# Fusion attention: clip stage removed from the row normalisation pipeline, with its buffer and semaphore

A Trainium2 kernel in raw Bass, reviewed for correctness before it was run.

## The reference

~~~python
import numpy as np
import jax
import jax.numpy as jnp
def _softmax(x, axis=-1):
    return jax.nn.softmax(x, axis=axis)
def _gelu(x):
    return jax.nn.gelu(x, approximate=True)
def _silu(x):
    return jax.nn.silu(x)
def _sigmoid(x):
    return jax.nn.sigmoid(x)
def _layernorm(x, axis=-1, eps=1e-05):
    m = jnp.mean(x, axis=axis, keepdims=True)
    v = jnp.var(x, axis=axis, keepdims=True)
    return (x - m) / jnp.sqrt(v + eps)
def _scatter_add(tgt, idx, src, axis=0):
    return tgt.at[idx].add(src)
def _segment_sum(src, seg, n):
    return jax.ops.segment_sum(src, seg, n)
kernel_name = 'mk_early_fusion_embed_d1_tok_img256_r4_4e968b'
def setup_inputs(seed: int=0):
    np.random.seed(seed)
    _w = jnp.asarray
    def _rec_inputs():
        import jax
        import jax.numpy as jnp
        _rk = jax.random.key(seed)
        x = -0.00040386 + 0.999972 * jax.random.normal(jax.random.fold_in(_rk, 1), (64, 128, 64, 3), jnp.float32)
        x_txt = jax.random.randint(jax.random.fold_in(_rk, 51), (64, 77), 0, 100, jnp.int32)
        return (x, x_txt)
    x, x_txt = _rec_inputs()
    def _L0_tok_setup():
        import jax, jax.numpy as jnp
        import numpy as np
        B, T, J, LAT = (128, 128, 64, 64)
        EPS = 1e-05
        def layernorm(x, g, b):
            m = jnp.mean(x, axis=-1, keepdims=True)
            v = jnp.var(x, axis=-1, keepdims=True)
            return (x - m) * jax.lax.rsqrt(v + EPS) * g + b
        def conv2d(x, w, b, pad):
            y = jax.lax.conv_general_dilated(x, w, window_strides=(1, 1), padding=pad, dimension_numbers=('NCHW', 'OIHW', 'NCHW'))
            return y + b[None, :, None, None]
        key = jax.random.key(seed)
        ks = jax.random.split(key, 10)
        s = 0.02
        return {'x': jax.random.normal(ks[0], (B, T, J, 3), dtype=jnp.float32), 'ln0_g': jnp.ones((J * 3,), jnp.float32), 'ln0_b': jnp.zeros((J * 3,), jnp.float32), 'ln1_g': jnp.ones((J * 2,), jnp.float32), 'ln1_b': jnp.zeros((J * 2,), jnp.float32), 'conv1_w': jax.random.normal(ks[1], (T, T, 5, 3), jnp.float32) * s, 'conv1_b': jnp.zeros((T,), jnp.float32), 'conv2_w': jax.random.normal(ks[2], (T, T, 5, 2), jnp.float32) * s, 'conv2_b': jnp.zeros((T,), jnp.float32), 'conv3_w': jax.random.normal(ks[3], (2 * T, T, 5, 2), jnp.float32) * s, 'conv3_b': jnp.zeros((2 * T,), jnp.float32), 'out_w': jax.random.normal(ks[4], (2 * J, LAT), jnp.float32) * s, 'out_b': jnp.zeros((LAT,), jnp.float32)}
    _L0_tok_all = _L0_tok_setup()
    _L0_tok_in = {k: v for k, v in _L0_tok_all.items() if k in ('ln0_g', 'ln0_b', 'ln1_g', 'ln1_b', 'conv1_w', 'conv1_b', 'conv2_w', 'conv2_b', 'conv3_w', 'conv3_b', 'out_w', 'out_b')}
    del _L0_tok_all
    def _L0_txt_setup():
        import math
        import jax, jax.numpy as jnp
        import numpy as np
        L, H, D, F, V, S = (4, 8, 64, 256, 100, 512)
        DH = D // H
        EPS = 1e-05
        def positional_encoding(seq_len, d):
            pos = jnp.arange(seq_len, dtype=jnp.float32)[:, None]
            div = jnp.exp(jnp.arange(0, d, 2, dtype=jnp.float32) * (-math.log(10000.0) / d))
            pe = jnp.zeros((seq_len, d), dtype=jnp.float32)
            pe = pe.at[:, 0::2].set(jnp.sin(pos * div))
            pe = pe.at[:, 1::2].set(jnp.cos(pos * div))
            return pe
        def layer_norm(x, g, b):
            mu = jnp.mean(x, axis=-1, keepdims=True)
            var = jnp.mean(jnp.square(x - mu), axis=-1, keepdims=True)
            return (x - mu) * jax.lax.rsqrt(var + EPS) * g + b
        key = jax.random.key(seed)
        ks = jax.random.split(key, 16)
        tokens = jax.random.randint(ks[0], (4, S), 0, V)
        emb = jax.random.normal(ks[1], (V, D), jnp.float32) * 0.02
        emb = emb.at[0].set(0.0)
        def w(k, shape):
            fan = shape[-2] + shape[-1]
            return jax.random.uniform(k, shape, jnp.float32, -1.0, 1.0) * math.sqrt(6.0 / fan)
        return dict(tokens=tokens, emb=emb, Wq=w(ks[2], (L, D, D)), bq=jnp.zeros((L, D)), Wv=w(ks[3], (L, D, D)), bv=jnp.zeros((L, D)), Wo=w(ks[4], (L, D, D)), bo=jnp.zeros((L, D)), W1=w(ks[5], (L, D, F)), b1=jnp.zeros((L, F)), W2=w(ks[6], (L, F, D)), b2=jnp.zeros((L, D)), ln1_g=jnp.ones((L, D)), ln1_b=jnp.zeros((L, D)), ln2_g=jnp.ones((L, D)), ln2_b=jnp.zeros((L, D)), fin_g=jnp.ones((D,)), fin_b=jnp.zeros((D,)))
    _L0_txt_all = _L0_txt_setup()
    _L0_txt_in = {k: v for k, v in _L0_txt_all.items() if k in ('emb', 'Wq', 'bq', 'Wv', 'bv', 'Wo', 'bo', 'W1', 'b1', 'W2', 'b2', 'ln1_g', 'ln1_b', 'ln2_g', 'ln2_b', 'fin_g', 'fin_b')}
    del _L0_txt_all
    def _L0_attn_setup():
        import jax, jax.numpy as jnp
        import numpy as np
        DIM = 64
        HEADS = 4
        HEAD_DIM = DIM // HEADS
        SCALE = HEAD_DIM ** (-0.5)
        key = jax.random.key(seed)
        ks = jax.random.split(key, 9)
        B, N, C = (2, 1024, DIM)
        x = jax.random.normal(ks[0], (B, N, C), dtype=jnp.float32)
        lim = np.sqrt(6.0 / (C + C)).astype(np.float32)
        def w(k):
            return jax.random.uniform(k, (C, C), dtype=jnp.float32, minval=-lim, maxval=lim)
        return {'x': x, 'Wq': w(ks[1]), 'bq': jnp.zeros((C,), jnp.float32), 'Wk': w(ks[2]), 'bk': jnp.zeros((C,), jnp.float32), 'Wv': w(ks[3]), 'bv': jnp.zeros((C,), jnp.float32), 'Wo': w(ks[4]), 'bo': jnp.zeros((C,), jnp.float32)}
    _L0_attn_all = _L0_attn_setup()
    _L0_attn_in = {k: v for k, v in _L0_attn_all.items() if k in ('Wq', 'bq', 'Wk', 'bk', 'Wv', 'bv', 'Wo', 'bo')}
    del _L0_attn_all
    def _L0_ffn_setup():
        import jax, jax.numpy as jnp
        import numpy as np
        C = 64
        HID = 256
        E = 8
        TEMP = 1.0
        key = jax.random.key(seed)
        ks = jax.random.split(key, 7)
        x = jax.random.normal(ks[0], (8, 4096, C), dtype=jnp.float32)
        W1 = jax.random.normal(ks[1], (C, HID), dtype=jnp.float32) * 0.02
        b1 = jnp.zeros((HID,), dtype=jnp.float32)
        Wg = jax.random.normal(ks[2], (HID, E), dtype=jnp.float32) * 0.02
        bg = jnp.zeros((E,), dtype=jnp.float32)
        Wd = jax.random.normal(ks[3], (E, HID, C), dtype=jnp.float32) * 0.02
        bd = jnp.zeros((E, C), dtype=jnp.float32)
        return {'x': x, 'W1': W1, 'b1': b1, 'Wg': Wg, 'bg': bg, 'Wd': Wd, 'bd': bd}
    _L0_ffn_all = _L0_ffn_setup()
    _L0_ffn_in = {k: v for k, v in _L0_ffn_all.items() if k in ('W1', 'b1', 'Wg', 'bg', 'Wd', 'bd')}
    del _L0_ffn_all
    return {'x': x, 'x_txt': x_txt, 'L0_tok_ln0_g': _L0_tok_in['ln0_g'], 'L0_tok_ln0_b': _L0_tok_in['ln0_b'], 'L0_tok_ln1_g': _L0_tok_in['ln1_g'], 'L0_tok_ln1_b': _L0_tok_in['ln1_b'], 'L0_tok_conv1_w': _L0_tok_in['conv1_w'], 'L0_tok_conv1_b': _L0_tok_in['conv1_b'], 'L0_tok_conv2_w': _L0_tok_in['conv2_w'], 'L0_tok_conv2_b': _L0_tok_in['conv2_b'], 'L0_tok_conv3_w': _L0_tok_in['conv3_w'], 'L0_tok_conv3_b': _L0_tok_in['conv3_b'], 'L0_tok_out_w': _L0_tok_in['out_w'], 'L0_tok_out_b': _L0_tok_in['out_b'], 'L0_txt_emb': _L0_txt_in['emb'], 'L0_txt_Wq': _L0_txt_in['Wq'], 'L0_txt_bq': _L0_txt_in['bq'], 'L0_txt_Wv': _L0_txt_in['Wv'], 'L0_txt_bv': _L0_txt_in['bv'], 'L0_txt_Wo': _L0_txt_in['Wo'], 'L0_txt_bo': _L0_txt_in['bo'], 'L0_txt_W1': _L0_txt_in['W1'], 'L0_txt_b1': _L0_txt_in['b1'], 'L0_txt_W2': _L0_txt_in['W2'], 'L0_txt_b2': _L0_txt_in['b2'], 'L0_txt_ln1_g': _L0_txt_in['ln1_g'], 'L0_txt_ln1_b': _L0_txt_in['ln1_b'], 'L0_txt_ln2_g': _L0_txt_in['ln2_g'], 'L0_txt_ln2_b': _L0_txt_in['ln2_b'], 'L0_txt_fin_g': _L0_txt_in['fin_g'], 'L0_txt_fin_b': _L0_txt_in['fin_b'], 'L0_attn_Wq': _L0_attn_in['Wq'], 'L0_attn_bq': _L0_attn_in['bq'], 'L0_attn_Wk': _L0_attn_in['Wk'], 'L0_attn_bk': _L0_attn_in['bk'], 'L0_attn_Wv': _L0_attn_in['Wv'], 'L0_attn_bv': _L0_attn_in['bv'], 'L0_attn_Wo': _L0_attn_in['Wo'], 'L0_attn_bo': _L0_attn_in['bo'], 'L0_ffn_W1': _L0_ffn_in['W1'], 'L0_ffn_b1': _L0_ffn_in['b1'], 'L0_ffn_Wg': _L0_ffn_in['Wg'], 'L0_ffn_bg': _L0_ffn_in['bg'], 'L0_ffn_Wd': _L0_ffn_in['Wd'], 'L0_ffn_bd': _L0_ffn_in['bd']}
def reference(x, x_txt, L0_tok_ln0_g, L0_tok_ln0_b, L0_tok_ln1_g, L0_tok_ln1_b, L0_tok_conv1_w, L0_tok_conv1_b, L0_tok_conv2_w, L0_tok_conv2_b, L0_tok_conv3_w, L0_tok_conv3_b, L0_tok_out_w, L0_tok_out_b, L0_txt_emb, L0_txt_Wq, L0_txt_bq, L0_txt_Wv, L0_txt_bv, L0_txt_Wo, L0_txt_bo, L0_txt_W1, L0_txt_b1, L0_txt_W2, L0_txt_b2, L0_txt_ln1_g, L0_txt_ln1_b, L0_txt_ln2_g, L0_txt_ln2_b, L0_txt_fin_g, L0_txt_fin_b, L0_attn_Wq, L0_attn_bq, L0_attn_Wk, L0_attn_bk, L0_attn_Wv, L0_attn_bv, L0_attn_Wo, L0_attn_bo, L0_ffn_W1, L0_ffn_b1, L0_ffn_Wg, L0_ffn_bg, L0_ffn_Wd, L0_ffn_bd):
    import jax
    import jax.numpy as jnp
    def _L0_tok_ref(x, ln0_g, ln0_b, ln1_g, ln1_b, conv1_w, conv1_b, conv2_w, conv2_b, conv3_w, conv3_b, out_w, out_b):
        import jax, jax.numpy as jnp
        import numpy as np
        B, T, J, LAT = (128, 128, 64, 64)
        EPS = 1e-05
        def layernorm(x, g, b):
            m = jnp.mean(x, axis=-1, keepdims=True)
            v = jnp.var(x, axis=-1, keepdims=True)
            return (x - m) * jax.lax.rsqrt(v + EPS) * g + b
        def conv2d(x, w, b, pad):
            y = jax.lax.conv_general_dilated(x, w, window_strides=(1, 1), padding=pad, dimension_numbers=('NCHW', 'OIHW', 'NCHW'))
            return y + b[None, :, None, None]
        b, t, j, d = x.shape
        h = layernorm(x.reshape(b, t, j * 3), ln0_g, ln0_b).reshape(b, t, j, 3)
        h = jax.nn.relu(conv2d(h, conv1_w, conv1_b, ((2, 2), (1, 1))))
        h = layernorm(h.reshape(b, t, j * 3), ln0_g, ln0_b).reshape(b, t, j, 3)
        h = jax.nn.relu(conv2d(h, conv2_w, conv2_b, ((2, 2), (0, 0))))
        h = layernorm(h.reshape(b, t, j * 2), ln1_g, ln1_b).reshape(b, t, j, 2)
        h = jax.nn.relu(conv2d(h, conv3_w, conv3_b, ((2, 2), (0, 0))))
        h = h.reshape(b, 2 * t, j)
        res = jnp.concatenate([h[:, :t, :], h[:, t:, :]], axis=2)
        res = layernorm(res, ln1_g, ln1_b)
        return res @ out_w + out_b
    def _L0_txt_ref(tokens, emb, Wq, bq, Wv, bv, Wo, bo, W1, b1, W2, b2, ln1_g, ln1_b, ln2_g, ln2_b, fin_g, fin_b):
        import math
        import jax, jax.numpy as jnp
        import numpy as np
        L, H, D, F, V, S = (4, 8, 64, 256, 100, 512)
        DH = D // H
        EPS = 1e-05
        def positional_encoding(seq_len, d):
            pos = jnp.arange(seq_len, dtype=jnp.float32)[:, None]
            div = jnp.exp(jnp.arange(0, d, 2, dtype=jnp.float32) * (-math.log(10000.0) / d))
            pe = jnp.zeros((seq_len, d), dtype=jnp.float32)
            pe = pe.at[:, 0::2].set(jnp.sin(pos * div))
            pe = pe.at[:, 1::2].set(jnp.cos(pos * div))
            return pe
        def layer_norm(x, g, b):
            mu = jnp.mean(x, axis=-1, keepdims=True)
            var = jnp.mean(jnp.square(x - mu), axis=-1, keepdims=True)
            return (x - mu) * jax.lax.rsqrt(var + EPS) * g + b
        B, Sq = tokens.shape
        x = emb[tokens] + positional_encoding(Sq, D)[None]
        scale = 1.0 / math.sqrt(DH)
        for i in range(L):
            q = (x @ Wq[i] + bq[i]).reshape(B, Sq, H, DH).transpose(0, 2, 1, 3)
            k = (x @ Wv[i] + bv[i]).reshape(B, Sq, H, DH).transpose(0, 2, 1, 3)
            v = (x @ Wv[i] + bv[i]).reshape(B, Sq, H, DH).transpose(0, 2, 1, 3)
            scores = jnp.einsum('bhqd,bhkd->bhqk', q, k) * scale
            attn = jax.nn.softmax(scores, axis=-1)
            o = jnp.einsum('bhqk,bhkd->bhqd', attn, v)
            o = o.transpose(0, 2, 1, 3).reshape(B, Sq, D)
            y = o @ Wo[i] + bo[i]
            x = x + layer_norm(y, ln1_g[i], ln1_b[i])
            h = jax.nn.gelu(x @ W1[i] + b1[i], approximate=False)
            y = h @ W2[i] + b2[i]
            x = x + layer_norm(y, ln2_g[i], ln2_b[i])
        return layer_norm(x, fin_g, fin_b)
    def _L0_attn_ref(x, Wq, bq, Wk, bk, Wv, bv, Wo, bo):
        import jax, jax.numpy as jnp
        import numpy as np
        DIM = 64
        HEADS = 4
        HEAD_DIM = DIM // HEADS
        SCALE = HEAD_DIM ** (-0.5)
        B, N, C = x.shape
        x = jnp.clip(x, -10000.0, 10000.0)
        def heads(t):
            return t.reshape(B, N, HEADS, HEAD_DIM).transpose(0, 2, 1, 3)
        q = heads((x @ Wq.T + bq).astype(jnp.float32))
        k = heads((x @ Wk.T + bk).astype(jnp.float32))
        v = heads((x @ Wv.T + bv).astype(jnp.float32))
        attn = jnp.einsum('bhnd,bhmd->bhnm', q, k) * SCALE
        attn = jax.nn.softmax(attn, axis=-1)
        out = jnp.einsum('bhnm,bhmd->bhnd', attn, v)
        out = out.transpose(0, 2, 1, 3).reshape(B, N, C)
        out = out.astype(jnp.bfloat16).astype(jnp.float32)
        return out @ Wo.T + bo
    def _L0_ffn_ref(x, W1, b1, Wg, bg, Wd, bd):
        import jax, jax.numpy as jnp
        import numpy as np
        C = 64
        HID = 256
        E = 8
        TEMP = 1.0
        orig_shape = x.shape
        xf = x.reshape(-1, orig_shape[-1])
        H = jax.nn.gelu(xf @ W1 + b1, approximate=False)
        probs = jax.nn.softmax((H @ Wg + bg) / TEMP, axis=-1)
        assign = jnp.argmax(probs, axis=-1)
        out = jnp.zeros_like(xf)
        for e in range(Wd.shape[0]):
            y = H @ Wd[e] + bd[e]
            sel = (assign == e)[:, None]
            out = out + jnp.where(sel, probs[:, e:e + 1] * y, 0.0)
        return out.reshape(orig_shape)
    h = _L0_tok_ref(x, L0_tok_ln0_g, L0_tok_ln0_b, L0_tok_ln1_g, L0_tok_ln1_b, L0_tok_conv1_w, L0_tok_conv1_b, L0_tok_conv2_w, L0_tok_conv2_b, L0_tok_conv3_w, L0_tok_conv3_b, L0_tok_out_w, L0_tok_out_b)
    h = jnp.concatenate([h, _L0_txt_ref(x_txt, L0_txt_emb, L0_txt_Wq, L0_txt_bq, L0_txt_Wv, L0_txt_bv, L0_txt_Wo, L0_txt_bo, L0_txt_W1, L0_txt_b1, L0_txt_W2, L0_txt_b2, L0_txt_ln1_g, L0_txt_ln1_b, L0_txt_ln2_g, L0_txt_ln2_b, L0_txt_fin_g, L0_txt_fin_b)], axis=1)
    h = h + _L0_attn_ref(_layernorm(h, axis=-1), L0_attn_Wq, L0_attn_bq, L0_attn_Wk, L0_attn_bk, L0_attn_Wv, L0_attn_bv, L0_attn_Wo, L0_attn_bo)
    h = h + _L0_ffn_ref(_layernorm(h, axis=-1), L0_ffn_W1, L0_ffn_b1, L0_ffn_Wg, L0_ffn_bg, L0_ffn_Wd, L0_ffn_bd)
    return h
_drawn_inputs = setup_inputs
def setup_inputs(seed=0):
    import zlib
    import numpy as np
    out = dict(_drawn_inputs(seed))
    spreads = {'L0_tok_ln0_g': (1.0, 0.2),
     'L0_tok_ln0_b': (0.0, 0.1),
     'L0_tok_ln1_g': (1.0, 0.2),
     'L0_tok_ln1_b': (0.0, 0.1),
     'L0_tok_conv1_b': (0.0, 0.1),
     'L0_tok_conv2_b': (0.0, 0.282),
     'L0_tok_conv3_b': (0.0, 0.1),
     'L0_tok_out_b': (0.0, 0.1),
     'L0_txt_bq': (0.0, 0.8),
     'L0_txt_bv': (0.0, 0.1),
     'L0_txt_bo': (0.0, 0.1),
     'L0_txt_b1': (0.0, 0.1),
     'L0_txt_b2': (0.0, 0.1),
     'L0_txt_ln1_g': (1.0, 0.2),
     'L0_txt_ln1_b': (0.0, 0.1),
     'L0_txt_ln2_g': (1.0, 0.2),
     'L0_txt_ln2_b': (0.0, 0.1),
     'L0_txt_fin_g': (1.0, 0.2),
     'L0_txt_fin_b': (0.0, 0.1),
     'L0_attn_bq': (0.0, 0.436),
     'L0_attn_bk': (0.0, 0.8),
     'L0_attn_bv': (0.0, 0.1),
     'L0_attn_bo': (0.0, 0.1),
     'L0_ffn_b1': (0.0, 0.8),
     'L0_ffn_bg': (0.0, 0.35),
     'L0_ffn_bd': (0.0, 0.529)}
    factors = {'L0_txt_emb': 6.778, 'L0_ffn_W1': 8.0, 'L0_ffn_Wg': 8.0, 'L0_ffn_Wd': 8.0}
    for name, (base, spread) in spreads.items():
        noise = np.random.default_rng([zlib.crc32(name.encode()), seed]).standard_normal(out[name].shape)
        drawn = base * np.exp(spread * noise) if base else spread * noise
        out[name] = jnp.asarray(drawn.astype(out[name].dtype))
    for name, factor in factors.items():
        out[name] = (out[name] * factor).astype(out[name].dtype)
    return out
~~~

## The kernel before

This version passed the check below.

Parts that the change does not touch are left out, as marked.

~~~python
from contextlib import ExitStack
import numpy as np
import concourse.bass as bass
from concourse import mybir
F32 = mybir.dt.float32
F32R = mybir.dt.float32r
BF16 = mybir.dt.bfloat16
I32 = mybir.dt.int32
ALU = mybir.AluOpType
ACT = mybir.ActivationFunctionType
AX = mybir.AxisListType
P = 128
EPS = 1e-5
B = 64
T, J, LAT = 128, 64, 64
QUAD = 4
JP = J + 4
class Count:
    def __init__(self, base):
        self.base, self.k = base, 0
    def up(self, by=1):
        self.k += by
        return self.base + self.k
class Program:
# ... lines 25 to 27 left out
    def sb(self, name, shape, dtype=F32):
        return self.ctx.enter_context(self.nc.sbuf_tensor(name, shape, dtype))
    def psum(self, ctx, name, shape, dtype=F32):
        return ctx.enter_context(self.nc.psum_tensor(name, shape, dtype))
    def sem(self, name):
        return self.ctx.enter_context(self.nc.semaphore(name))
# ... lines 34 to 37 left out
def image_branch(p, x, wts, ident, h_img, later_loads):
    nc = p.nc
    TAPS = (15, 10, 10)
    KD = (3, 2, 2)
    COLS = (3, 3, 2, 1)
    OUT_HALVES = (1, 1, 2)
    with ExitStack() as ctx:
        def sb(name, shape, dtype=F32):
            return ctx.enter_context(nc.sbuf_tensor(name, shape, dtype))
# ... lines 47 to 61 left out
        with ExitStack() as setup:
            raw = [setup.enter_context(nc.sbuf_tensor(f"im_raw{c}", [P, OUT_HALVES[c], P * TAPS[c]], F32))
# ... lines 64 to 148 left out
        U = p.quads
# ... lines 150 to 160 left out
        STATS = QUAD
        FULL = STATS + QUAD
        TURN = 3 * FULL + STATS
# ... lines 164 to 169 left out
        with nc.Block() as block:
# ... lines 171 to 185 left out
            def _(dve):
                def statistics(src, c, half_ready=None):
# ... lines 188 to 194 left out
                    dve.wait_ge(dve_step, c.up(QUAD))
                    dve.tensor_scalar(var_eps[:], mean_var[:, :, 1], EPS, None, ALU.add).then_inc(var_ready, 1)
                def normalise(src, size, gain, shift, c, norms, cuts, first=False, by_column=False,
                              half_ready=None):
                    statistics(src, c, half_ready)
                    for b in range(QUAD):
# ... lines 201 to 204 left out
                        dve.scalar_tensor_tensor(out=to, in0=img, scalar=mean_var[:, b, 0:1], in1=by,
                                                 op0=ALU.subtract, op1=ALU.mult).then_inc(dve_step, 1)
                    dve.wait_ge(dve_step, c.up(QUAD))
                    dve.wait_ge(rstd_ready, norms.up())
                    if not first:
                        dve.wait_ge(lo_ready, cuts.up() - 1)
# ... lines 211 to 214 left out
                def last_norm(c, norms):
                    statistics(act_out[2], c)
                    dve.wait_ge(rstd_ready, norms.up())
                    for b in range(QUAD):
                        last = dve.tensor_scalar(res[:, b], act_out[2][:, b], mean_var[:, b, 0:1], rstd[:, b:b + 1],
# ... lines 220 to 255 left out
            def _(pool):
                def rstd_of(norms):
                    pool.wait_ge(var_ready, norms.up())
                    pool.tensor_tensor(rstd[:], var_eps[:], power[:], ALU.pow).then_inc(rstd_ready, 1)
                def lo_of(c, par, cuts):
                    cols = COLS[c]
# ... lines 262 to 400 left out
S_TXT = 77
SP_TXT = S_TXT + 1
D = 64
LAYERS, HEADS, FF, VOCAB = 4, 8, 256, 100
DH = D // HEADS
SEC = {}
# ... lines 407 to 410 left out
W_COLS = _at
W_ATT = SEC["ff1"][0]
ROWS_OF = ("bv", "bo", "ln1_g", "ln1_b", "b2", "ln2_g", "ln2_b")
GROUP = 32
HPT = P // GROUP
TENSORS = HEADS // HPT
# ... lines 417 to 464 left out
def text_branch(p, inputs, ident, h_txt):
    nc, S = p.nc, p.samples
    U = p.quads
    R = S_TXT
    QW = QUAD * SP_TXT
    SCALE = 1.0 / float(np.sqrt(DH))
    with ExitStack() as ctx:
        def sb(name, shape, dtype=F32):
            return ctx.enter_context(nc.sbuf_tensor("tx_" + name, shape, dtype))
# ... lines 474 to 480 left out
        V = sb("V", [P, 2, QUAD, HEADS, DH + 1])
# ... lines 482 to 484 left out
        QP = sb("QP", [P, 2, TENSORS, SP_TXT], F32R)
        mpad = sb("mpad", [R, TENSORS, P], F32R)
        power = sb("power", [P, QUAD])
        with ExitStack() as setup:
            def tmp(name, shape, dtype=F32):
                return setup.enter_context(nc.sbuf_tensor("tx_" + name, shape, dtype))
# ... lines 491 to 502 left out
            with nc.Block() as block:
# ... lines 504 to 521 left out
                def _(dve):
# ... lines 523 to 532 left out
                    dve.wait_ge(masks, 8)
                    dve.tensor_tensor(lo_rows[:, 0:1], steps[:, 1:2], steps[:, 2:3], ALU.subtract).then_inc(masks, 1)
                    dve.tensor_tensor(lo_rows[:, 1:2], steps[:, 0:1], steps[:, 1:2], ALU.subtract).then_inc(masks, 1)
                    dve.tensor_tensor(steps[:, 4:5], steps[:, 2:3], steps[:, 3:4], ALU.subtract).then_inc(masks, 1)
                    dve.wait_ge(masks, 11)
                    dve.wait_ge(inputs.small_loaded, inputs.N_SMALL * 16)
# ... lines 539 to 549 left out
                    for src, hi, lo in pairs:
                        dve.tensor_tensor(lo, src, hi.bitcast(F32), ALU.subtract).then_inc(cut, 1)
                    dve.wait_ge(cut, 8)
                    for part in range(2):
# ... lines 554 to 600 left out
        KF = sb("KF", [P, TENSORS, QW], F32R)
        QF = sb("QF", [P, 2, TENSORS, QUAD, SP_TXT], F32R)
        KB = sb("KB", [P, 2, TENSORS, HPT, QW], F32R)
        PT = sb("PT", [P, 2, TENSORS, HPT * SP_TXT])
# ... lines 605 to 613 left out
        HT = sb("HT", [P, 2, 2, QW])
# ... lines 615 to 669 left out
        def ln_scale(pool, n, par):
            pool.wait_ge(y_var, n + 1)
            pool.tensor_tensor(rstd[:, par], var_eps[:, par], power[0:R], ALU.pow).then_inc(y_rstd, 1)
            pool.wait_ge(y_rstd, n + 1)
            pool.tensor_tensor(neg_mean_rstd[:, par], neg_mean[:, par], rstd[:, par], ALU.mult).then_inc(y_scale, 1)
        def ln_norm(act, n, par, samples=range(QUAD)):
            act.wait_ge(y_scale, n + 1)
# ... lines 677 to 691 left out
        with nc.Block() as block:
            @block.vector
            def _(dve):
# ... lines 695 to 718 left out
                def find_max(nb):
                    dve.wait_ge(scored, nb + 1)
                    dve.tensor_reduce(mpad[0:R].rearrange("p t (j r) -> p t j r", r=GROUP)[:, :, :, 3 * DH],
                                      scores[0:R, :, 0:HPT * SP_TXT].rearrange("p t (j s) -> p t j s", j=HPT)[:, :, :, 0:R],
                                      AX.X, ALU.max, negate=True).then_inc(max_set, 1)
                def join_max(nb, par, b):
                    dve.wait_ge(max_turned, nb + 1)
# ... lines 726 to 864 left out
            def _(act):
                def hi(rows_f32, split, done):
                    act.activation(split[0:R, :, 0:D], rows_f32, ACT.Copy).then_inc(done, 1)
                def set_turned(dst, turned, done, n):
                    act.wait_ge(turned, n + 1)
# ... lines 870 to 883 left out
                def copy_outs(nb):
                    act.wait_ge(weighed, nb + 1)
                    act.activation(oU[:], outT, ACT.Copy).then_inc(out_copied, 1)
                def gelu(n, par):
                    act.wait_ge(f_up, n + 1)
# ... lines 889 to 966 left out
            def _(pe):
# ... lines 968 to 1053 left out
                turn(xs, x_cut, x_turned, 0)
                pe.wait_ge(xT_set, 1)
                pe.wait_ge(w_set, 1)
                for i in range(2):
                    project(0, i)
                with pe.Fori(0, LAYERS) as l:
# ... lines 1060 to 1066 left out
                    def attention(g, par, first, last2, last):
                        n = l * U + g
                        ln = norm_at(l, g - 1, False)
                        for b in range(QUAD):
# ... lines 1071 to 1095 left out
                            if b == 0 and not last:
                                pe.wait_ge(xT_set, n + 2)
                                if first or isinstance(g, int) and g == 1:
                                    pe.wait_ge(v_set, n + 1)
# ... lines 1100 to 1121 left out
                    def feed_forward(g, par, first, last2, last):
# ... lines 1123 to 1130 left out
                        else:
                            pe.wait_ge(w_set, l * 5 + 6)
                            pe.wait_ge(xT_set, n + 2)
                            pe.wait_ge(y_set, norm_at(l, g, True) + 1)
                            for i in range(2):
# ... lines 1136 to 1145 left out
        with nc.Block() as block:
# ... lines 1147 to 1169 left out
            def _(pool):
# ... lines 1171 to 1174 left out
                def quad(q, par, first):
                    n = end_at(q)
                    pool.wait_ge(y_var, n + 1)
                    pool.tensor_tensor(rstd[:, par], var_eps[:, par], power[0:R], ALU.pow).then_inc(y_rstd, 1)
                    pool.wait_ge(y_rstd, n + 1)
                    pool.tensor_tensor(neg_mean_rstd[:, par], neg_mean[:, par], rstd[:, par], ALU.mult)\
# ... lines 1181 to 1189 left out
                    act.wait_ge(y_scale, n + 1)
                    for b in range(QUAD):
                        last = act.activation(yn[:, par, b], quads(q)[:, b], ACT.Identity,
                                              bias=neg_mean_rstd[:, par, b:b + 1], scale=rstd[:, par, b:b + 1])
                    last.then_inc(y_normed, 1)
                over_quads(act, quad)
SEQ = T + S_TXT
SEQP = SEQ + 1
TILES = ((0, T), (T, S_TXT))
A_HEADS = 4
A_DH = D // A_HEADS
A_GROUP = 64
A_HPT = P // A_GROUP
A_TENSORS = A_HEADS // A_HPT
A_HALF = A_TENSORS * P
CLIP = 10000.0
EXPERTS = 8
def live(n):
    return not isinstance(n, int) or 0 <= n < B
def due(value):
    return not isinstance(value, int) or value > 0
def set_stats(dve, rows_of, mean_var, stats, neg_mean, var_eps, aggregated, var_ready, m, between=None):
    for t, (_, n) in enumerate(TILES):
        dve.bn_stats(stats[0:n, t], rows_of(m, t))
    if between:
        between()
    dve.drain()
    for t, (_, n) in enumerate(TILES):
        last = dve.bn_aggr(mean_var[0:n, t], stats[0:n, t])
    last.then_inc(aggregated, 1)
    dve.wait_ge(aggregated, m + 1)
    dve.tensor_scalar(neg_mean[:], mean_var[:, :, 0], -1.0, None, ALU.mult)
    dve.tensor_scalar(var_eps[:], mean_var[:, :, 1], EPS, None, ALU.add).then_inc(var_ready, 1)
class AttentionInputs:
    MATS = ("Wq", "Wk", "Wv", "Wo")
# ... lines 1225 to 1231 left out
    def load(self, q):
# ... lines 1233 to 1238 left out
        with self.nc.allow_non_contiguous_dma(reason="biases as columns, beside the heads' rows"):
            for at, m in ((0, "bq"), (4, "bk")):
                for h in range(A_HEADS):
                    t, j = h // A_HPT, h % A_HPT
                    src = wts[m][h * A_DH:(h + 1) * A_DH].rearrange("(n a) -> n a", a=1)
                    for copy in range(3):
                        r = A_GROUP * j + A_DH * copy
                        q.dma_start(self.cols[r:r + A_DH, at + t:at + t + 1], src).then_inc(self.loaded, 16)
def set_scale(pool, neg_mean, var_eps, power, rstd, neg_mean_rstd, var_ready, rstd_ready, scale_ready, m):
    pool.wait_ge(var_ready, m + 1)
    pool.tensor_tensor(rstd[:], var_eps[:], power[:], ALU.pow).then_inc(rstd_ready, 1)
    pool.wait_ge(rstd_ready, m + 1)
    pool.tensor_tensor(neg_mean_rstd[:], neg_mean[:], rstd[:], ALU.mult).then_inc(scale_ready, 1)
def norm_rows(act, rows_of, z, rstd, neg_mean_rstd, scale_ready, normed, m):
    act.wait_ge(scale_ready, m + 1)
    for t, (_, n) in enumerate(TILES):
        last = act.activation(z[0:n, t], rows_of(m, t), ACT.Identity, bias=neg_mean_rstd[0:n, t:t + 1],
                              scale=rstd[0:n, t:t + 1])
    last.then_inc(normed, 1)
def fusion_attention(p, inputs, ident, rows_of):
    nc = p.nc
    SCALE = 1.0 / float(np.sqrt(A_DH))
    with ExitStack() as ctx:
        def sb(name, shape, dtype=F32):
            return ctx.enter_context(nc.sbuf_tensor("at_" + name, shape, dtype))
        def sem(name):
            return p.sem("at_" + name)
        wq, wk = sb("wq", [P, 2, A_HALF], F32R), sb("wk", [P, 2, A_HALF], F32R)
        wv, wo = sb("wv", [P, 2, D], F32R), sb("wo", [D + 1, 2, D], F32R)
        bv, cols = inputs.bv, inputs.cols
        lo_rows, head_rows = sb("lo_rows", [P, 2]), sb("head_rows", [P, A_HPT])
        power = sb("power", [P, 2])
        stats, mean_var = sb("stats", [P, 2, 6]), sb("mean_var", [P, 2, 2])
        var_eps, rstd = sb("var_eps", [P, 2]), sb("rstd", [P, 2])
        neg_mean, neg_mean_rstd = sb("neg_mean", [P, 2]), sb("neg_mean_rstd", [P, 2])
        z, zc = sb("z", [P, 2, D]), sb("zc", [P, 2, D])
        xs = sb("xs", [P, 2, 2 * D], F32R)
        xT = sb("xT", [P, SEQP], F32R)
        qk_lo = sb("qk_lo", [P, 2, SEQP], F32R)
        KF = sb("KF", [P, A_TENSORS, SEQP], F32R)
        QF = sb("QF", [P, 2, A_TENSORS, SEQP], F32R)
        KB = sb("KB", [P, 2, A_TENSORS, A_HPT, SEQP], F32R)
        QP = sb("QP", [P, 2, A_TENSORS, SEQP], F32R)
        mpad = sb("mpad", [P, 2, A_TENSORS, P], F32R)
        PT = sb("PT", [P, 2, A_TENSORS, A_HPT * SEQP])
        V = sb("V", [P, 2, 2, A_HEADS, A_DH + 1])
        oU = sb("oU", [P, SEQP])
        rsum = sb("rsum", [P, 2, A_HEADS])
        o_rows = sb("o_rows", [P, 2, 2, P], BF16)
        oT = sb("oT", [D + 1, SEQP], F32R)
        ident_bf = sb("ident_bf", [P, P], BF16)
# ... lines 1290 to 1295 left out
        with ExitStack() as setup:
            def tmp(name, shape, dtype=F32):
                return setup.enter_context(nc.sbuf_tensor("at_" + name, shape, dtype))
# ... lines 1299 to 1306 left out
            with nc.Block() as block:
                @block.scalar
                def _(act):
                    act.wait_ge(turned, 1)
                    act.activation(hi[:], turn, ACT.Copy).then_inc(w_hi, 1)
                @block.gpsimd
                def _(pool):
# ... lines 1314 to 1335 left out
                def _(dve):
# ... lines 1337 to 1345 left out
                    dve.wait_ge(masks, 8)
                    dve.tensor_tensor(lo_rows[:, 0:1], steps[:, 1:2], steps[:, 2:3], ALU.subtract).then_inc(masks, 1)
                    dve.tensor_tensor(lo_rows[:, 1:2], steps[:, 0:1], steps[:, 1:2], ALU.subtract).then_inc(masks, 1)
                    dve.tensor_tensor(steps[:, 4:5], steps[:, 2:3], steps[:, 3:4], ALU.subtract).then_inc(masks, 1)
                    dve.wait_ge(masks, 11)
                    dve.wait_ge(inputs.loaded, inputs.N * 16)
                    dve.tensor_tensor(cols[:, 4:6], cols[:, 4:6], steps[:, 4:5].broadcast_to([P, 2]), ALU.add)\
                        .then_inc(ones_set, 1)
                    dve.wait_ge(w_hi, 1)
                    dve.tensor_tensor(lo[:], turn, hi[:].bitcast(F32), ALU.subtract).then_inc(w_lo, 1)
                    dve.tensor_copy(wo[D:D + 1, 0], bo[D:D + 1]).then_inc(w_lo, 1)
                    dve.wait_ge(w_lo, 2)
                    for part, src in ((0, hi), (1, lo)):
                        for k, dst in ((0, wq), (1, wk)):
                            place_heads(dve, dst[:, part:part + 1], src[:, k:k + 1].bitcast(F32), A_DH, A_GROUP, placed)
                        dve.tensor_copy(wv[:, part], src[:, 2].bitcast(F32))
                        dve.tensor_copy(wo[0:D, part], src[0:D, 3].bitcast(F32))
                    dve.tensor_tensor(wo[D:D + 1, 1], bo[D:D + 1], wo[D:D + 1, 0].bitcast(F32), ALU.subtract)
                    dve.wait_ge(ones_set, 1)
                    for at, who in ((0, 0), (4, 1)):
                        dve.tensor_scalar(cols[:, at + 2:at + 4], cols[:, at:at + 2], lo_rows[:, who:who + 1],
                                          None, ALU.mult)
        aggregated, var_ready, rstd_ready, scale_ready, normed, z_ready, x_hi, x_cut, x_turned, xT_set = (
            sem("aggregated"), sem("var_ready"), sem("rstd_ready"), sem("scale_ready"), sem("normed"), sem("z_ready"), sem("x_hi"),
            sem("x_cut"), sem("x_turned"), sem("xT_set"))
        projected, lo_part, qk_cut, k_split, v_made, v_set = (
            sem("projected"), sem("lo_part"), sem("qk_cut"), sem("k_split"), sem("v_made"), sem("v_set"))
        scored, max_set, max_turned, q_set = sem("scored"), sem("max_set"), sem("max_turned"), sem("q_set")
        out_copied, outs_turned = sem("out_copied"), sem("outs_turned")
        scored_t, exped, weighed, sums_inv, o_set, o_turned, oT_set, y_made, y_added = (
            sem("scored_t"), sem("exped"), sem("weighed"), sem("sums_inv"), sem("o_set"), sem("o_turned"),
            sem("oT_set"), sem("y_made"), sem("y_added"))
        def each_step(eng, step):
            for n in range(-3, 2):
                step(n, n % 2)
            with eng.Fori(1, B // 2 - 2) as i:
                step(i * 2, 0)
                step(i * 2 + 1, 1)
            for n in range(B - 4, B + 1):
                step(n, n % 2)
        with nc.Block() as block:
            @block.vector
            def _(dve):
                def find_max(m, tile):
# ... lines 1390 to 1393 left out
                    dve.tensor_reduce(mpad[0:n, tile].rearrange("p t (j r) -> p t j r", r=A_GROUP)[:, :, :, 3 * A_DH],
                                      scores[0:n, :, 0:A_HPT * SEQP].rearrange("p t (j s) -> p t j s", j=A_HPT)[:, :, :, 0:SEQ],
                                      AX.X, ALU.max, negate=True).then_inc(max_set, 1)
                def join_max(m, par):
                    dve.wait_ge(max_turned, m + 1)
# ... lines 1399 to 1407 left out
                        dve.wait_ge(k_split, m * 2)
                    dve.scalar_tensor_tensor(out=dst, in0=work[(i + 1) % 2][:, 0:SEQP],
                                             scalar=cols[:, (0 if is_q else 4) + t:(1 if is_q else 5) + t],
                                             in1=qk_lo[:, i % 2].bitcast(F32), op0=ALU.add, op1=ALU.subtract)\
                        .then_inc(qk_cut, 1)
                def set_v(m, par):
                    dve.wait_ge(v_made, m + 1)
                    if due(m - 1):
                        dve.wait_ge(weighed, m - 1)
                    for tile, (_, n) in enumerate(TILES):
                        last = dve.tensor_tensor(
                            V[0:n, par, tile, :, 0:A_DH],
                            work[1][0:n, tile * D:(tile + 1) * D].rearrange("p (h c) -> p h c", h=A_HEADS),
                            bv[0:n].rearrange("p (h c) -> p h c", h=A_HEADS), ALU.add)
                    last.then_inc(v_set, 1)
                def clip_z(m):
                    dve.wait_ge(normed, m + 1)
                    if due(m):
                        dve.wait_ge(x_cut, m)
                    dve.tensor_scalar(zc[:], z[:], -CLIP, CLIP, ALU.max, ALU.min).then_inc(z_ready, 1)
                def normalise_o(m, par):
                    dve.wait_ge(outs_turned, m + 1)
                    if due(m - 1):
                        dve.wait_ge(o_turned, m - 1)
                    dve.reciprocal(rsum[:], outs[:, :, :, A_DH]).then_inc(sums_inv, 1)
                    dve.wait_ge(sums_inv, m + 1)
                    dve.tensor_tensor(o_rows[:, par, :, 0:D].rearrange("p a (h c) -> p a h c", h=A_HEADS), outs[:, :, :, 0:A_DH],
                                      rsum[:].unsqueeze(3).broadcast_to([P, 2, A_HEADS, A_DH]), ALU.mult)\
                        .then_inc(o_set, 1)
                def add_y(m):
                    dve.wait_ge(y_made, m + 1)
                    for tile, (_, n) in enumerate(TILES):
                        last = dve.tensor_tensor(rows_of(m, tile), rows_of(m, tile),
                                                 work[1][0:n, tile * D:(tile + 1) * D], ALU.add)
                    last.then_inc(y_added, 1)
                def step(n, par):
                    if live(n + 3):
                        set_stats(dve, rows_of, mean_var, stats, neg_mean, var_eps, aggregated, var_ready, n + 3,
                                  between=(lambda: find_max(n + 1, 0)) if live(n + 1) else None)
                    elif live(n + 1):
                        find_max(n + 1, 0)
                    if live(n - 1):
                        add_y(n - 1)
                    if live(n + 1):
                        find_max(n + 1, 1)
                    if live(n + 2):
                        cut_qk(n + 2, 0, par)
                        cut_qk(n + 2, 1, par)
                    if live(n + 3):
                        clip_z(n + 3)
                    if live(n + 1):
                        join_max(n + 1, 1 - par)
                    if live(n + 2):
                        cut_qk(n + 2, 2, par)
                        cut_qk(n + 2, 3, par)
                    if live(n):
                        normalise_o(n, par)
                    if live(n + 2):
                        set_v(n + 2, par)
                each_step(dve, step)
            @block.gpsimd
            def _(pool):
                def step(n, par):
                    if live(n + 3):
                        set_scale(pool, neg_mean, var_eps, power, rstd, neg_mean_rstd, var_ready, rstd_ready,
                                  scale_ready, n + 3)
                    if live(n + 2):
                        m = n + 2
                        if due(m * 2 - 2):
                            pool.wait_ge(scored_t, m * 2 - 2)
                        for t in range(A_TENSORS):
                            pool.wait_ge(qk_cut, m * 4 + (t + 1))
                            pool.tensor_tensor(KB[:, par, t],
                                               KF[:, t].bitcast(F32).unsqueeze(1).broadcast_to([P, A_HPT, SEQP]),
                                               head_rows[:].unsqueeze(2).broadcast_to([P, A_HPT, SEQP]), ALU.mult)\
                                .then_inc(k_split, 1)
                    if live(n + 3):
                        pool.wait_ge(x_hi, n + 4)
                        pool.tensor_tensor(xs[:, :, D:], zc[:], xs[:, :, 0:D].bitcast(F32), ALU.subtract)\
                            .then_inc(x_cut, 1)
                each_step(pool, step)
            @block.scalar
            def _(act):
                def exp(m, tile):
                    n = TILES[tile][1]
                    act.wait_ge(scored_t, m * 2 + (tile + 1))
                    if tile == 0 and due(m):
                        act.wait_ge(weighed, m)
                    act.activation(PT[0:n, tile], scores_t[0:n, :, 0:A_HPT * SEQP], ACT.Exp, scale=SCALE)\
                        .then_inc(exped, 1)
                def part_lo(m, i):
                    t, is_q = i % 2, i // 2
                    at = (2 if is_q else 6) + t
                    act.wait_ge(projected, m * 4 + (i + 1))
# ... lines 1502 to 1505 left out
                def step(n, par):
                    if live(n):
                        exp(n, 0)
                    if live(n - 1):
                        act.wait_ge(o_turned, n)
                        if due(n - 1):
                            act.wait_ge(y_made, n - 1)
                        act.activation(oT[0:D, 0:SEQ], work[0][:].bitcast(BF16)[0:D, 0:SEQ], ACT.Copy).then_inc(oT_set, 1)
                    if live(n):
                        exp(n, 1)
                    if live(n + 2):
                        act.wait_ge(x_turned, n + 3)
                        if due(n + 2):
                            act.wait_ge(v_made, n + 2)
                        act.activation(xT[:, 0:SEQ], work[0][:, 0:SEQ], ACT.Copy).then_inc(xT_set, 1)
                        part_lo(n + 2, 0)
                        part_lo(n + 2, 1)
                    if live(n + 3):
                        norm_rows(act, rows_of, z, rstd, neg_mean_rstd, scale_ready, normed, n + 3)
                    if live(n):
                        act.wait_ge(weighed, n + 1)
                        if due(n):
                            act.wait_ge(outs_turned, n)
                        act.activation(oU[:], outT[:, 0:SEQP], ACT.Copy).then_inc(out_copied, 1)
                    if live(n + 2):
                        part_lo(n + 2, 2)
                        part_lo(n + 2, 3)
                    if live(n + 3):
                        act.wait_ge(z_ready, n + 4)
                        if due(n + 3):
                            act.wait_ge(x_turned, n + 3)
                        act.activation(xs[:, :, 0:D], zc[:], ACT.Copy).then_inc(x_hi, 1)
                each_step(act, step)
            @block.tensor
            def _(pe):
                def score(m, par, tile):
                    at, n = TILES[tile]
                    if tile == 0:
                        pe.wait_ge(k_split, m * 2 + 2)
                        pe.wait_ge(qk_cut, m * 4 + 4)
                    if due(m * 2 + tile):
                        pe.wait_ge(max_set, m * 2 + tile)
                    for t in range(A_TENSORS):
                        last = pe.matmul(scores[0:n, t, 0:A_HPT * SEQP], QF[:, par, t, at:at + n],
                                         KB[:, par, t].rearrange("p j s -> p (j s)"), start=True, stop=True)
                    last.then_inc(scored, 1)
                def score_t(m, par, tile):
# ... lines 1553 to 1562 left out
                def turn_x(m):
                    pe.wait_ge(x_cut, m + 1)
                    if due(m):
                        pe.wait_ge(qk_cut, m * 4)
                    if due(m - 2):
                        pe.wait_ge(oT_set, m - 2)
                    for tile, (at, n) in enumerate(TILES):
                        last = pe.transpose(work[0][:, at:at + n], xs[0:n, tile].bitcast(F32), ident[0:n, 0:n])
                    last.then_inc(x_turned, 1)
                def project(m, i):
                    t, wgt = i % 2, wq if i // 2 else wk
                    if i == 0:
                        pe.wait_ge(xT_set, m + 1)
                        if due(m):
                            pe.wait_ge(v_set, m)
# ... lines 1578 to 1692 left out
def experts(p, inputs, ident, rows_of, out):
    nc = p.nc
    HALVES = FF // P
    WIDE = EXPERTS * D
    G = 4
    with ExitStack() as ctx:
        def sb(name, shape, dtype=F32):
            return ctx.enter_context(nc.sbuf_tensor("ex_" + name, shape, dtype))
# ... lines 1701 to 1713 left out
        H = sb("H", [P, 2, HALVES, SEQP])
# ... lines 1715 to 1728 left out
        with ExitStack() as setup:
            def tmp(name, shape, dtype=F32):
                return setup.enter_context(nc.sbuf_tensor("ex_" + name, shape, dtype))
# ... lines 1732 to 1767 left out
        GATE_STEPS = 6
# ... lines 1769 to 1776 left out
        with nc.Block() as block:
            @block.sync
            def _(sp):
                def step(n, k):
                    if k % 2 == 1 and live(n):
                        sp.wait_ge(added, n * 2 + 2)
                        for tile, (at, rows) in enumerate(TILES):
                            sp.dma_start(out[bass.ds(n - 1, 2), at:at + rows].rearrange("b s d -> s b d"),
                                         rows_of(n - 1, tile, 2)).then_inc(stored, 16)
                each_step(sp, step)
                sp.wait_ge(stored, B * 16)
            @block.vector
            def _(dve):
                def choose(q):
                    wide = [P, 2 * G, EXPERTS]
                    base = q * GATE_STEPS
                    dve.wait_ge(gated, q * G + G)
                    dve.tensor_reduce(top[:], logits[:], AX.X, ALU.max).then_inc(gate_step, 1)
                    dve.wait_ge(gate_step, base + 1)
                    dve.tensor_tensor(less[:], logits[:], top[:].unsqueeze(2).broadcast_to(wide), ALU.subtract)\
# ... lines 1797 to 1801 left out
                    dve.wait_ge(gate_step, base + 2)
                    dve.tensor_reduce(first[:], chosen[:], AX.X, ALU.max).then_inc(gate_step, 1)
                    dve.wait_ge(gate_exp, q + 1)
                    dve.tensor_reduce(e_sum[:], e_less[:], AX.X, ALU.add).then_inc(gate_step, 1)
# ... lines 1806 to 1813 left out
                def combine(m, b, par, tile):
# ... lines 1815 to 1822 left out
                    dve.wait_ge(y_summed, m * 2 + (tile + 1))
                    dve.tensor_tensor(rows_of(m, tile), rows_of(m, tile), summed[0:n, tile], ALU.add).then_inc(added, 1)
                def step(n, k):
                    b, par = k % G, k % 2
                    if live(n + 7):
                        if due(n + 7):
                            dve.wait_ge(scale_ready, n + 7)
                        set_stats(dve, rows_of, mean_var, stats, neg_mean, var_eps, aggregated, var_ready, n + 7)
                    if live(n):
# ... lines 1832 to 1838 left out
                QREG = [None]
# ... lines 1840 to 1848 left out
            def _(pool):
                def step(n, k):
# ... lines 1851 to 1858 left out
                    if live(n + 7):
                        pool.wait_ge(x_hi, n + 8)
                        pool.tensor_tensor(xs[:, :, D:], z[:], xs[:, :, 0:D].bitcast(F32), ALU.subtract)\
                            .then_inc(x_cut, 1)
                each_step(pool, step)
            @block.scalar
            def _(act):
                def step(n, k, q):
# ... lines 1867 to 1873 left out
                    if live(n + 5):
# ... lines 1875 to 1883 left out
                        if due(m * 2 - 14):
                            act.wait_ge(y_made, m * 2 - 14)
                        act.activation(H_hi[:, slot], H[:, slot % 2], ACT.Copy).then_inc(h_hi, 1)
                    if live(n + 6):
                        m = n + 6
                        act.wait_ge(x_turned, m + 1)
                        if due(m - 1):
                            act.wait_ge(up_done, m - 1)
                        act.activation(xT[:, (k + 6) % 2, 0:SEQ], turned_x[:, 0:SEQ], ACT.Copy).then_inc(xT_set, 1)
                    if live(n + 7):
                        m = n + 7
                        if due(m):
                            act.wait_ge(x_cut, m)
                        norm_rows(act, rows_of, z, rstd, neg_mean_rstd, scale_ready, z_ready, m)
                        act.wait_ge(z_ready, m + 1)
                        if due(m):
                            act.wait_ge(x_turned, m)
                        act.activation(xs[:, :, 0:D], z[:], ACT.Copy).then_inc(x_hi, 1)
                    if k % G == G - 1 and live(n + 4):
                        act.wait_ge(gate_sum, q + 1)
# ... lines 1904 to 1912 left out
            def _(pe):
# ... lines 1914 to 1924 left out
                def step(n, k, q):
                    if live(n + 5):
                        m = n + 5
                        pe.wait_ge(xT_set, m + 1)
                        if due(m):
                            pe.wait_ge(gelu_done, m)
# ... lines 1931 to 1942 left out
                    if live(n + 6):
                        m = n + 6
                        pe.wait_ge(x_cut, m + 1)
                        if due(m):
                            pe.wait_ge(xT_set, m)
                        if due(m - 1):
                            pe.wait_ge(logits_copied, m - 1)
                        for tile, (at, rows) in enumerate(TILES):
                            last = pe.transpose(turned_x[:, at:at + rows], xs[0:rows, tile].bitcast(F32),
                                                ident[0:rows, 0:rows])
                        last.then_inc(x_turned, 1)
                    if live(n + 4):
                        for tile, (at, rows) in enumerate(TILES):
# ... lines 1956 to 1960 left out
                    if live(n + 5):
                        m, slot = n + 5, (k + 5) % 8
                        pe.wait_ge(h_cut, m + 1)
                        if live(m + 1):
                            pe.wait_ge(xT_set, m + 2)
                        acc = turned_x[0:EXPERTS, P * 2:P * 2 + SEQP]
                        for half in range(HALVES):
# ... lines 1968 to 1979 left out
IMAGE_WEIGHTS = ("ln0_g", "ln0_b", "ln1_g", "ln1_b", "conv1_w", "conv1_b", "conv2_w", "conv2_b", "conv3_w",
                 "conv3_b", "out_w", "out_b")
TEXT_WEIGHTS = ("emb", "Wq", "bq", "Wv", "bv", "Wo", "bo", "W1", "b1", "W2", "b2", "ln1_g", "ln1_b", "ln2_g",
                "ln2_b", "fin_g", "fin_b")
ATTENTION_WEIGHTS = ("Wq", "bq", "Wk", "bk", "Wv", "bv", "Wo", "bo")
EXPERT_WEIGHTS = ("W1", "b1", "Wg", "bg", "Wd", "bd")
def early_fusion_embed(nc, x, x_txt, pos, weights, out):
    def of(prefix, names):
        return {name: weights[prefix + name] for name in names}
    with ExitStack() as ctx:
        p = Program(nc, ctx, B)
        ident = p.sb("ident", [P, P])
        h_img, h_txt = p.sb("h_img", [T, B, LAT]), p.sb("h_txt", [S_TXT, B, D])
        def rows_of(n, tile, count=None):
            h = h_txt if tile else h_img
            v = h[:, bass.ds(n, count or 1)]
# ... lines 1996 to 2010 left out
def kernel(**inputs):
# ... lines 2012 to 2017 left out
    dram = {name: nc.dram_tensor(name, a.shape, _mybir.dt.from_np(a.dtype), kind="ExternalInput").ap()
            for name, a in arrays.items()}
    out = nc.dram_tensor("out", (B, T + S_TXT, D), F32, kind="ExternalOutput").ap()
# ... lines 2021 to 2025 left out
~~~

## The change

The reference clips the normalised rows to ±10000, and a layer norm over 64 values can never reach that bound, so the clip is dropped. The Scalar engine's `norm_rows` now raises `z_ready` itself. The high and low parts of `xs` are cut straight from `z`, which saves one Vector instruction per sample, the buffer `zc` and the semaphore `normed`. A wait on `x_cut` before `norm_rows` protects `z` from being overwritten while the Pool engine still reads it.

~~~diff
--- before.py
+++ after.py
@@ -1201,9 +1201,8 @@
 A_GROUP = 64
 A_HPT = P // A_GROUP
 A_TENSORS = A_HEADS // A_HPT
 A_HALF = A_TENSORS * P
-CLIP = 10000.0
 EXPERTS = 8
 def live(n):
     return not isinstance(n, int) or 0 <= n < B
 def due(value):
@@ -1270,9 +1269,9 @@
         power = sb("power", [P, 2])
         stats, mean_var = sb("stats", [P, 2, 6]), sb("mean_var", [P, 2, 2])
         var_eps, rstd = sb("var_eps", [P, 2]), sb("rstd", [P, 2])
         neg_mean, neg_mean_rstd = sb("neg_mean", [P, 2]), sb("neg_mean_rstd", [P, 2])
-        z, zc = sb("z", [P, 2, D]), sb("zc", [P, 2, D])
+        z = sb("z", [P, 2, D])
         xs = sb("xs", [P, 2, 2 * D], F32R)
         xT = sb("xT", [P, SEQP], F32R)
         qk_lo = sb("qk_lo", [P, 2, SEQP], F32R)
         KF = sb("KF", [P, A_TENSORS, SEQP], F32R)
@@ -1364,10 +1363,10 @@
                     dve.wait_ge(ones_set, 1)
                     for at, who in ((0, 0), (4, 1)):
                         dve.tensor_scalar(cols[:, at + 2:at + 4], cols[:, at:at + 2], lo_rows[:, who:who + 1],
                                           None, ALU.mult)
-        aggregated, var_ready, rstd_ready, scale_ready, normed, z_ready, x_hi, x_cut, x_turned, xT_set = (
-            sem("aggregated"), sem("var_ready"), sem("rstd_ready"), sem("scale_ready"), sem("normed"), sem("z_ready"), sem("x_hi"),
+        aggregated, var_ready, rstd_ready, scale_ready, z_ready, x_hi, x_cut, x_turned, xT_set = (
+            sem("aggregated"), sem("var_ready"), sem("rstd_ready"), sem("scale_ready"), sem("z_ready"), sem("x_hi"),
             sem("x_cut"), sem("x_turned"), sem("xT_set"))
         projected, lo_part, qk_cut, k_split, v_made, v_set = (
             sem("projected"), sem("lo_part"), sem("qk_cut"), sem("k_split"), sem("v_made"), sem("v_set"))
         scored, max_set, max_turned, q_set = sem("scored"), sem("max_set"), sem("max_turned"), sem("q_set")
@@ -1419,13 +1418,8 @@
                             V[0:n, par, tile, :, 0:A_DH],
                             work[1][0:n, tile * D:(tile + 1) * D].rearrange("p (h c) -> p h c", h=A_HEADS),
                             bv[0:n].rearrange("p (h c) -> p h c", h=A_HEADS), ALU.add)
                     last.then_inc(v_set, 1)
-                def clip_z(m):
-                    dve.wait_ge(normed, m + 1)
-                    if due(m):
-                        dve.wait_ge(x_cut, m)
-                    dve.tensor_scalar(zc[:], z[:], -CLIP, CLIP, ALU.max, ALU.min).then_inc(z_ready, 1)
                 def normalise_o(m, par):
                     dve.wait_ge(outs_turned, m + 1)
                     if due(m - 1):
                         dve.wait_ge(o_turned, m - 1)
@@ -1452,10 +1446,8 @@
                         find_max(n + 1, 1)
                     if live(n + 2):
                         cut_qk(n + 2, 0, par)
                         cut_qk(n + 2, 1, par)
-                    if live(n + 3):
-                        clip_z(n + 3)
                     if live(n + 1):
                         join_max(n + 1, 1 - par)
                     if live(n + 2):
                         cut_qk(n + 2, 2, par)
@@ -1482,9 +1474,9 @@
                                                head_rows[:].unsqueeze(2).broadcast_to([P, A_HPT, SEQP]), ALU.mult)\
                                 .then_inc(k_split, 1)
                     if live(n + 3):
                         pool.wait_ge(x_hi, n + 4)
-                        pool.tensor_tensor(xs[:, :, D:], zc[:], xs[:, :, 0:D].bitcast(F32), ALU.subtract)\
+                        pool.tensor_tensor(xs[:, :, D:], z[:], xs[:, :, 0:D].bitcast(F32), ALU.subtract)\
                             .then_inc(x_cut, 1)
                 each_step(pool, step)
             @block.scalar
             def _(act):
@@ -1520,9 +1512,11 @@
                         act.activation(xT[:, 0:SEQ], work[0][:, 0:SEQ], ACT.Copy).then_inc(xT_set, 1)
                         part_lo(n + 2, 0)
                         part_lo(n + 2, 1)
                     if live(n + 3):
-                        norm_rows(act, rows_of, z, rstd, neg_mean_rstd, scale_ready, normed, n + 3)
+                        if due(n + 3):
+                            act.wait_ge(x_cut, n + 3)
+                        norm_rows(act, rows_of, z, rstd, neg_mean_rstd, scale_ready, z_ready, n + 3)
                     if live(n):
                         act.wait_ge(weighed, n + 1)
                         if due(n):
                             act.wait_ge(outs_turned, n)
@@ -1533,9 +1527,9 @@
                     if live(n + 3):
                         act.wait_ge(z_ready, n + 4)
                         if due(n + 3):
                             act.wait_ge(x_turned, n + 3)
-                        act.activation(xs[:, :, 0:D], zc[:], ACT.Copy).then_inc(x_hi, 1)
+                        act.activation(xs[:, :, 0:D], z[:], ACT.Copy).then_inc(x_hi, 1)
                 each_step(act, step)
             @block.tensor
             def _(pe):
                 def score(m, par, tile):
~~~

## The check

The check is the build for the chip, then a run in the instruction-level simulator with its race detector on. The run must end, and the outputs must be finite and agree with the reference within bounds. The ways it can end:

A. it passes
B. a data race: two accesses to the same memory (SBUF, PSUM or DRAM) that nothing orders, a PSUM bank conflict among them
C. a semaphore race: a wait that different increments can meet, or an increment or clear that is not ordered with a wait and can change what the wait sees
D. deadlock or hang: instructions wait on each other for ever, whether the build finds the cycle, the simulator stops, or the run times out
E. NaN or inf turns up in an output or on the way
F. wrong values: finite, but they differ from the reference by more than the check allows
G. a read of memory that was never written or still holds another tile's data, or an access out of bounds
H. the build refuses the kernel: no space, an operand or instruction that the hardware rules do not allow, or a check of the builder such as low-precision accumulation
I. the chip stops the program with an error

## The review, before the run

**Numerics.** A normalised row of 64 values is bounded by sqrt(63), about 7.9, so the clip at 10000 changed nothing. The split into `xs[:, :, 0:D]` and `xs[:, :, D:]` keeps its dtypes and shapes.

**Uninitialised rows.** `norm_rows` writes `z[0:77, 1]`, while the copy and the subtraction read `z[:]`. The old `clip_z` also read all of `z[:]`, and `set_stats` reads all of `mean_var`, so a fill in the setup that is not shown is likely. The transposes take only `xs[0:n, tile]`. A small doubt remains: if `z` held NaN there, max/min might have hidden it.

**`z`.** The Scalar engine writes it; the Scalar engine (`x_hi`) and Pool (`x_cut`) read it. Before writing sample m, the new `act.wait_ge(x_cut, n + 3)` requires m cuts, so Pool has finished m-1. Pool reads only after `pool.wait_ge(x_hi, n + 4)`, which follows `z_ready`. Safe.

**`xs`.** The high part waits for `x_turned`, and the low part follows `x_hi`. Safe.

**Counts.** `z_ready` rises once per sample, from `last.then_inc(normed, 1)` inside `norm_rows`, which is now handed `z_ready`. The wait is n+4 for sample n+3. This matches over the prologue, the loop and the tail.

**Deadlock.** For n ≥ -2 the Scalar engine has already waited for `x_turned, n + 3`. `turn_x(n + 2)` itself waits for `x_cut` n+3, so the new wait adds no cycle.

**`rstd`, `neg_mean_rstd`.** Pool rewrites them in its next `set_scale`, after its wait on `x_hi`, which implies that `norm_rows` is done. Safe.

**`neg_mean`, `var_eps`.** These deserve the least trust. Each has a single buffer, written by the Vector engine in `set_stats(m)` and read by Pool in `set_scale(m)`. Forward order is `var_ready`. The reverse order, Pool's reads of m-1 before the Vector writes of m, has no wait inside `set_stats`, whose only wait is on the Vector engine's own `aggregated`.

Formerly `clip_z(m-1)` waited for `normed`. That came from `norm_rows`, which had waited for `scale_ready`, so the wait also proved that Pool had finished. It has been deleted.

In steady state the `between` hook still orders the pair. `find_max(n + 1, 0)` waits for `scored`, `score(n + 1)` waits for `k_split` at 2(n+1)+2, and Pool makes that split after `set_scale(n + 2)`. The hook runs before `neg_mean` and `var_eps` are written. So for n ≥ -1, up to the last statistics at n = 60, the order holds.

The hook exists only `if live(n + 1)`. Tracing the prologue:
- n = -3: the Vector engine runs `set_stats(0)`, and every other guarded call is for a negative sample. `clip_z(0)` used to stand here.
- n = -2: it runs `set_stats(1)` with `between=None`, because `live(-1)` is false. It executes bn_stats, drain and bn_aggr, waits for its own `aggregated` to reach 2, then writes `neg_mean` and `var_eps`.

No signal from Pool or the Scalar engine reaches the Vector engine before those writes. Pool may still be in `set_scale(0)`, reading `var_eps` for the pow or `neg_mean` for the product. The drain empties only the Vector engine. The Trainium skill, in "Trainium Architecture — The Big Picture", says that engines synchronise only through semaphores.

The experts stage, which has no clip, guards this reuse with `dve.wait_ge(scale_ready, n + 7)` before `set_stats`. Attention has no such line. Pool may well win in practice, since its two instructions are tiny, so the values could come out right; a detector that looks for ordering should still report it.

Chances: A 0.13, B 0.78, C 0.02, D 0.01, E 0.02, F 0.01, G 0.02, H 0.01, I 0.00.

Forecast: B

## The result

The version failed with a data race.

~~~text
RaceCondition: Single-core race (core 0)
WRITE(at_var_eps) without proper synchronization with prior op READ(at_var_eps) which is Pool instruction #1063, but this WRITE is only synchronized with Pool instructions through #1062.
Prior Instruction I-6943 :  PL TensorTensor wait:S[at_var_ready]>=1 out=[dt.float32@at_rstd_set:[[2, 128], [1, 2]]] in=[dt.float32@at_var_eps_set:[[2, 128], [1, 2]], dt.float32@at_power_set:[[2, 128], [1, 2]]] op=AluOpType.pow  update:S[at_rstd_ready]++1
Current Instruction I-6576 : DVE TensorScalarPtr out=[dt.float32@at_var_eps_set:[[2, 128], [1, 2]]] in=[dt.float32@at_mean_var_set+1:[[4, 128], [2, 2]], 0.00001] op0=AluOpType.add reverse0=False op1=AluOpType.bypass reverse1=False apply_transpose=False is_tensor_scalar_addr=False is_scalar_tensor_tensor=False is_tensor_tensor_scan=False negate_second_output=False  update:S[at_var_ready]++1
~~~

## The repair

A later version passed the same check. Against the failing version:

~~~diff
--- before.py
+++ after.py
@@ -1430,18 +1430,20 @@
                         .then_inc(o_set, 1)
                 def add_y(m):
                     dve.wait_ge(y_made, m + 1)
                     for tile, (_, n) in enumerate(TILES):
                         last = dve.tensor_tensor(rows_of(m, tile), rows_of(m, tile),
                                                  work[1][0:n, tile * D:(tile + 1) * D], ALU.add)
                     last.then_inc(y_added, 1)
                 def step(n, par):
                     if live(n + 3):
+                        if due(n + 3):
+                            dve.wait_ge(scale_ready, n + 3)
                         set_stats(dve, rows_of, mean_var, stats, neg_mean, var_eps, aggregated, var_ready, n + 3,
                                   between=(lambda: find_max(n + 1, 0)) if live(n + 1) else None)
                     elif live(n + 1):
                         find_max(n + 1, 0)
                     if live(n - 1):
                         add_y(n - 1)
                     if live(n + 1):
                         find_max(n + 1, 1)
                     if live(n + 2):
~~~

## Why

**What the change removed.** `var_eps` and `neg_mean` in the attention stage each have a single buffer. The Vector engine writes them in `set_stats`, and Pool reads them in `set_scale`. The forward order is `var_ready`. The reverse order is that Pool must finish sample m-1 before the Vector engine overwrites for sample m. No line of `set_stats` states it, because its only wait outside the `between` hook is `dve.wait_ge(aggregated, m + 1)`, a semaphore that the Vector engine raises itself.

The old `clip_z` supplied that order as a side effect. It held `dve.wait_ge(normed, m + 1)`. `normed` was raised by `norm_rows`, which first ran `act.wait_ge(scale_ready, m + 1)`, and `scale_ready` is raised by the second instruction of `set_scale`. With `clip_z` and `normed` deleted, that path from Pool through the Scalar engine to the Vector engine is gone. The new `act.wait_ge(x_cut, n + 3)` protects `z` but holds only the Scalar engine.

**Order of events.**
- At n = -3 the Vector engine runs `set_stats(0)`, which raises `var_ready` to 1. No other call in `step` is live, because each would act on a negative sample.
- Pool's `set_scale(0)` waits for `var_ready` at 1 and runs the pow, which reads `var_eps`. The tool prints this read with `wait:S[at_var_ready]>=1`. Since `set_scale(m)` waits for m + 1, it belongs to sample 0.
- At n = -2 the Vector engine runs `set_stats(1)`. The hook is `None`, because `live(n + 1)` is `live(-1)`. It writes `neg_mean`, then `var_eps`, having received nothing from `set_scale(0)`.

The reported write must be that of sample 1. Sample 0's write is ordered before the read by `var_ready`. From n = -1 the hook `find_max(n + 1, 0)` runs before the writes. It depends on `score`, which waits for `pe.wait_ge(k_split, m * 2 + 2)`, and Pool makes those splits after the `set_scale` call of the same step. The opening lines of this `find_max` are left out. Its wait on `scored` is inferred from the score/max handshake and from the text branch's version.

So the write "is only synchronized with Pool instructions through #1062", one short of the pow at #1063.

**The repair.** Two lines do everything: `if due(n + 3):` and `dve.wait_ge(scale_ready, n + 3)` before `set_stats`. For sample m = n + 3 the wait asks for m increments, so `set_scale(m - 1)` has completed its final multiply. That multiply waits for `rstd_ready`, so the pow is complete too. Both buffers are therefore covered.

This is a cure: it orders the real reads before the real writes. The experts stage has the same guard, `dve.wait_ge(scale_ready, n + 7)`. In later trips the wait appears to repeat what the hook already gives. The repair contains no other lines. It leaves the direct use of `z` and the move of `z_ready` as the change made them, and the version passed, so those parts are not the fault.

**Not settled.** The tool stopped at `var_eps`. `neg_mean` is written one instruction earlier and lacks the same order, but no message names it. The message lists the read as the prior operation, so nothing shows that a wrong value was produced in that run.

## On a chip

It could do harm on a chip: if Pool lagged behind the Vector engine's statistics for sample 1, sample 0 would be normalised with sample 1's variance or mean, giving finite wrong values and no error. This rests on the code and on the Trainium skill, "Trainium Architecture — The Big Picture", which says that engines synchronise only through semaphores and that unsynchronised access to one memory is a real hazard. How likely Pool is to lag that far is shown by nothing above.

## The review in hindsight

The review was right, and named the buffer that the tool reported and the trip that follows from the tool's wait value. The deciding step was to ask what the deleted wait had been proving besides its stated purpose: "so the wait also proved that Pool had finished. It has been deleted."

It then did not stop at the steady state, where `find_max` gives the order by another route. It traced the prologue and found that at n = -2 the second statistics run with `between=None`. The comparison with the experts stage, which carries `dve.wait_ge(scale_ready, n + 7)`, pointed to the line the repair later added.

The review listed `neg_mean` beside `var_eps`; the tool reported only `var_eps`. Its small doubt about unwritten rows of `z` did not come true, since the repaired version still reads all of `z[:]` and passed.

## What to carry to other kernels

When a stage is deleted from a pipeline, list everything its waits proved transitively, not only the data they guarded. A wait on one engine may be the only thing that protects a different single buffer from reuse. Check such a buffer's reverse order (last read before next write) in the prologue trips as well as the steady state, because conditional calls that carry the order later may not be live yet. A sibling stage without the deleted step may show which explicit wait is missing.
